# A change to a kernel

A Trainium2 kernel in raw Bass. Each change is traced through the code before it is run; then its result is given, and at the end why.

## The inputs

The reference program's inputs, by name, type and shape:

~~~text
x: float32 [8, 512, 256]
cond_1024: float32 [8, 256]
L0_cond_Wx: float32 [256, 1024]
L0_cond_Wh: float32 [256, 1024]
L0_cond_b: float32 [1024]
L1_cond_w_W: float32 [512, 512]
L1_cond_w_b: float32 [512]
L1_cond_wx_W: float32 [256, 256]
L1_cond_wx_b: float32 [256]
L1_cond_wh_W: float32 [256, 256]
L1_cond_wh_b: float32 [256]
~~~

## The kernel

This version passes the check below. Lines that stand in the diff are not repeated here, as marked.

~~~python
import concourse.bass as bass
from concourse import mybir
from contextlib import ExitStack
def recurrent_layers(nc, x, state0, wx0, wh0, b0, wx1, wh1, b1, out):
    F32 = mybir.dt.float32
    F16 = mybir.dt.float16
    ALU = mybir.AluOpType
    ACT = mybir.ActivationFunctionType
    AX = mybir.AxisListType
    P = 128
    STEPS = 512
    B = 8
    K = 2
    S = K * B
    PART = 2
    SP = K * PART * B
    CH = 4
    CHUNK = CH * S
# ... lines 19 to 26 stand in the diff
    ctx = ExitStack()
    with ctx:
        def sb(name, shape, dt=F32):
            return ctx.enter_context(nc.sbuf_tensor(name, shape, dt))
        def sem(name):
            return ctx.enter_context(nc.semaphore(name))
        xs = sb("xs", [P, STEPS * S])
        stage = sb("stage", [P, 2 * K * (M0 + M1) * P])
        WCOLS = {"wx0": M0 * P, "wh0": M0 * P, "wx1": M1 * P, "wh1": M1 * P}
        wparts = {n: sb(n + "_parts", [P, PART, K, c], F16) for n, c in WCOLS.items()}
        NB = M0 + 8
        bias = sb("bias", [P, NB])
        bias_hi = sb("bias_hi", [P, NB], F16)
        bias_lo = sb("bias_lo", [P, NB], F16)
        bias_mv = sb("bias_mv", [P, NB, CH, PART, B], F16)
        ones = sb("ones", [P, P])
        ident = sb("ident", [P, P], F16)
        cond = sb("cond", [P, S])
        x_parts = sb("x_parts", [P, 2, CH, K, PART, B], F16)
        x1_parts = sb("x1_parts", [P, 2, CH, K, PART, B], F16)
        h0_parts = sb("h0_parts", [P, K, PART, B], F16)
        h1_parts = sb("h1_parts", [P, K, PART, B], F16)
# ... lines 49 to 63 stand in the diff
        fresh = sb("fresh", [P, S])
        t_mem = sb("t_mem", [P, S])
        new = sb("new", [P, S])
# ... lines 67 to 80 stand in the diff
        ident_set, ident_ready = sem("ident_set"), sem("ident_ready")
# ... lines 82 to 99 stand in the diff
            at += K * c
        def staged(n):
            return stage[:, STAGE_AT[n]:STAGE_AT[n] + K * WCOLS[n]].rearrange("p (k c) -> p k c", k=K)
        SPLITS = [
            ("wx0", 0, 3 * K * P, WS / 2), ("wx0", 3 * K * P, 4 * K * P, WS),
            ("wh0", 0, 3 * K * P, WS / 4), ("wh0", 3 * K * P, 4 * K * P, WS / 2),
            ("wx1", 0, 2 * K * P, WS / 2), ("wx1", 2 * K * P, 3 * K * P, WS),
            ("wh1", 0, 3 * K * P, WS / 4),
        ]
        DONE = {n: 1 + max(i for i, s in enumerate(SPLITS) if s[0] == n) for n in WCOLS}
        FIRST = 16
        block = ctx.enter_context(nc.Block())
        LOOP_FROM, LOOP_TO = 2 * BODY, STEPS - BODY
        def slots(eng, slot):
            for t in range(LOOP_FROM):
                slot(0, 0, t)
            with eng.Fori(LOOP_FROM // BODY, LOOP_TO // BODY, 1) as turn:
                base, base_c = eng.snap(turn * BODY), eng.snap(turn * (BODY // CH))
                for t in range(BODY):
                    slot(base, base_c, t)
            for t in range(LOOP_TO, STEPS + LAG + 1):
# ... lines 121 to 126 stand in the diff
                return a[:, lo:hi]
            sp.dma_start(staged("wx0"), wx0).then_inc(dma_w["wx0"], 16)
            sp.dma_start(xs[:, 0:FIRST * S], rows(x, 0, FIRST * S)).then_inc(dma_x0, 16)
            sp.dma_start(staged("wh0"), wh0).then_inc(dma_w["wh0"], 16)
            sp.dma_start(staged("wx1"), wx1).then_inc(dma_w["wx1"], 16)
            sp.dma_start(staged("wh1"), wh1).then_inc(dma_w["wh1"], 16)
            sp.dma_start(xs[:, FIRST * S:], rows(x, FIRST * S, STEPS * S)).then_inc(dma_x, 16)
            W = BODY * S
            with sp.Fori(0, STEPS // BODY, 1) as n:
                sp.wait_ge(out_ready, n * 2 + 2)
                sp.dma_start(out[:, bass.ds(n * W, W)], xs[:, bass.ds(n * W, W)]).then_inc(out_stored, 16)
            sp.wait_ge(out_stored, 16 * (STEPS // BODY))
        @block.gpsimd
        def _(pool):
            pool.dma_start(cond[:, :], state0).then_inc(dma_small, 16)
            pool.dma_start(bias[:, 0:M0], b0).then_inc(dma_small, 16)
            pool.dma_start(bias[:, M0:NB], b1).then_inc(dma_small, 16)
            pool.memset(ones[:, :], WS).then_inc(ident_set, 1)
            pool.wait_ge(ident_set, 1)
            pool.affine_select(out=ident[:, :], in_=ones[:, :], compare_op=ALU.is_equal, fill=0.0,
# ... lines 147 to 181 stand in the diff
            V.tensor_scalar_mul(h1_half[:, :], cond[:, :], VS).then_inc(state_hi, 1)
            for lo, hi, f in ((0, 6, WS / 2), (6, 8, WS), (8, 14, WS / 2), (14, 16, WS)):
                ins = V.tensor_scalar_mul(bias_hi[:, lo:hi], bias[:, lo:hi], f)
            ins.then_inc(bias_split, 1)
            dve.wait_ge(state_hi, 1)
            for h in (h0_parts, h1_parts):
                V.scalar_tensor_tensor(out=parts(h, 1), in0=c3, scalar=2 * VS, in1=parts(h, 0),
                                       op0=ALU.mult, op1=ALU.subtract).then_inc(state_ready, 1)
            dve.wait_ge(bias_split, 1)
            for lo, hi, f in ((0, 6, WS / 2), (6, 8, WS), (8, 14, WS / 2), (14, 16, WS)):
                ins = V.scalar_tensor_tensor(out=bias_lo[:, lo:hi], in0=bias[:, lo:hi], scalar=f,
                                             in1=bias_hi[:, lo:hi], op0=ALU.mult, op1=ALU.subtract)
            ins.then_inc(bias_split, 1)
            dve.wait_ge(bias_split, 2)
            for q, src in ((0, bias_hi), (1, bias_lo)):
                for s in range(CH):
                    ins = V.tensor_copy(bias_mv[:, :, s, q, :], src[:, :].unsqueeze(2).to_broadcast([P, NB, B]))
            ins.then_inc(bias_ready, 1)
            def low(i):
                n, lo, hi, f = SPLITS[i]
                dve.wait_ge(hi_ready, i + 1)
                for k in range(K):
# ... lines 204 to 224 stand in the diff
                low(i)
            dve.wait_ge(dma_x, 16)
            def slot(base, b4, t):
                n = when(base, t)
                u = t - LAG
# ... lines 230 to 315 stand in the diff
                                           scalar=1 / (2 * VS), in1=here, op0=ALU.mult, op1=ALU.add).then_inc(out_ready, 1)
# ... lines 317 to 366 stand in the diff
            pe.wait_ge(bias_ready, 1)
# ... lines 368 to 374 stand in the diff
            def slot(base, b4, t):
# ... lines 376 to 406 stand in the diff
    import numpy as np
    import concourse.bacc as bacc
    from concourse import mybir as _mybir
    from concourse.bass_utils import run_bass_kernel_spmd
    n, steps, d = x.shape
    p, k = 128, d // 128
    def matrix(w):
        w = np.asarray(w)
        return np.ascontiguousarray(w.reshape(k, p, -1).transpose(1, 0, 2))
    def column(b):
        return np.asarray(b).reshape(-1, p).T
    w_W = np.asarray(L1_cond_w_W)
    arrays = {
        "x": np.ascontiguousarray(np.asarray(x).reshape(n, steps, k, p).transpose(3, 1, 2, 0)).reshape(p, -1),
        "state0": np.ascontiguousarray(np.asarray(cond_1024).reshape(n, k, p).transpose(2, 1, 0)).reshape(p, -1),
        "wx0": matrix(L0_cond_Wx), "wh0": matrix(L0_cond_Wh),
        "b0": np.ascontiguousarray(column(L0_cond_b)),
        "wx1": matrix(np.concatenate([w_W[:d], np.asarray(L1_cond_wx_W)], axis=1)),
        "wh1": matrix(np.concatenate([w_W[d:], np.asarray(L1_cond_wh_W)], axis=1)),
        "b1": np.ascontiguousarray(np.concatenate(
            [column(L1_cond_w_b), column(L1_cond_wh_b), column(L1_cond_wx_b)], axis=1)),
    }
    nc = bacc.Bacc("TRN2", target_bir_lowering=False, num_devices=1)
    args = [nc.dram_tensor(name, a.shape, _mybir.dt.float32, kind="ExternalInput").ap() for name, a in arrays.items()]
    out = nc.dram_tensor("out", [p, steps * k * n], _mybir.dt.float32, kind="ExternalOutput").ap()
    recurrent_layers(nc, *args, out)
    r = run_bass_kernel_spmd(nc, [arrays], core_ids=[0])
    got = np.asarray(r.results[0]["out"]).reshape(p, steps, k, n)
    return np.ascontiguousarray(got.transpose(3, 1, 2, 0)).reshape(n, steps, d)
~~~

## The check

Each version is built for the chip and then run in the instruction-level simulator with its race detector on. The run must end, and the outputs must be finite and agree with the reference within bounds. A version can fail by a data race, a semaphore race, a deadlock, NaN or inf, wrong values, a read of memory that it has not written, or a refusal by the build. The simulator fills memory that was never written with NaN and refuses most reads of bytes that still belong to an earlier tile. The race detector takes semaphore waits and drains, with what follows from them, as order. Queue order serves between TensorE's matmuls and transposes, except in the row-tile case below; on another engine it does not order a compute instruction's write after an earlier compute instruction's read, whatever the distance. It also counts as data races, when nothing orders them, two engines on one PSUM bank and 32-partition quadrant, reads included; two matmuls from different row tiles of one tiling mode into one bank and quadrant; and two Pool instructions in which different Q7 cores both read or both write the same 16 partitions, the cores being counted from each operand's start partition. A wait on an engine's compute instruction covers its earlier compute instructions. Most reads of SBUF or PSUM bytes last written under another tensor's name are refused, padding included.

## Change 1, to the kernel above

~~~diff
--- before.py
+++ after.py
@@ -19,8 +19,8 @@
     BODY = 2 * CH
     LAG = BODY
     M0, M1 = 8, 6
-    IFG = [0, 1, 2, 3, 6, 7]
-    OG = [4, 5]
+    GI, F, O = [6, 7, 0, 1], [2, 3], [4, 5]
+    HID, OUT, CAND, MEM = [0, 1], [2, 3], [4, 5], [4, 5]
     VS = 64.0
     WS = 64.0
     ACC = VS * WS
@@ -49,15 +49,22 @@
         h0_all = sb("h0_all", [P, BODY, S])
         h1_all = sb("h1_all", [P, BODY, S])
         h1_half = sb("h1_half", [P, S])
-        z_ifg = sb("z_ifg", [P, 3 * S])
+        z_gi = sb("z_gi", [P, 2 * S])
+        z_f = sb("z_f", [P, S])
         z_o = sb("z_o", [P, S])
-        cell = sb("cell", [P, 4 * S])
+        gi = sb("gi", [P, 2 * S])
+        t_f = sb("t_f", [P, S])
+        t_o = sb("t_o", [P, S])
+        o_gate = sb("o_gate", [P, S])
+        added = sb("added", [P, S])
+        kept = sb("kept", [P, S])
+        cell = sb("cell", [P, S])
+        t_cell = sb("t_cell", [P, S])
+        z_hid = sb("z_hid", [P, S])
+        z_cand = sb("z_cand", [P, S])
+        z_out = sb("z_out", [P, S])
+        t_hid = sb("t_hid", [P, S])
         t_out = sb("t_out", [P, S])
-        o_gate = sb("o_gate", [P, S])
-        prod = sb("prod", [P, 2 * S])
-        t_cell = sb("t_cell", [P, S])
-        z_1 = sb("z_1", [P, 3 * S])
-        t_1 = sb("t_1", [P, 2 * S])
         gated = sb("gated", [P, S])
         mem = sb("mem", [P, S])
         keep = sb("keep", [P, S])
@@ -67,14 +74,17 @@
         xm = sb("xm", [P, 2, CH, S])
         def bank(name):
             return ctx.enter_context(nc.psum_tensor(name, [P, 512], F32))
-        pI = [bank(f"p_ifg{i}") for i in range(2)]
-        pO = [bank(f"p_o{i}") for i in range(2)]
-        pG = [bank(f"p_gates1_{i}") for i in range(2)]
-        pX = [bank(f"p_xm{i}") for i in range(2)]
-        def cols(t, tiles):
-            return t[:, 0:CH * tiles * PART * B].rearrange("p (t m q b) -> p t m q b", t=CH, m=tiles, q=PART)
-        vI, vO = [cols(t, 6) for t in pI], [cols(t, 2) for t in pO]
-        vG, vX = [cols(t, 6) for t in pG], [cols(t, 2) for t in pX]
+        WIDTH = CH * PART * B
+        b_gi = [bank(f"b_gi_out_mem{i}") for i in range(2)]
+        b_f = [bank(f"b_f_cand{i}") for i in range(2)]
+        b_o = [bank(f"b_o{i}") for i in range(2)]
+        b_hid = [bank(f"b_hid{i}") for i in range(2)]
+        def cols(banks, first, tiles):
+            return [t[:, first * WIDTH:(first + tiles) * WIDTH]
+                    .rearrange("p (t m q b) -> p t m q b", t=CH, m=tiles, q=PART) for t in banks]
+        s_gi, s_out, s_mem = cols(b_gi, 0, 4), cols(b_gi, 4, 2), cols(b_gi, 6, 2)
+        s_f, s_cand = cols(b_f, 0, 2), cols(b_f, 2, 2)
+        s_o, s_hid = cols(b_o, 0, 2), cols(b_hid, 0, 2)
         dma_x0, dma_x, dma_small = sem("dma_x0"), sem("dma_x"), sem("dma_small")
         dma_w = {n: sem("dma_" + n) for n in WCOLS}
         out_stored = sem("out_stored")
@@ -82,18 +92,19 @@
         hi_ready, lo_ready = sem("hi_ready"), sem("lo_ready")
         bias_split, bias_ready = sem("bias_split"), sem("bias_ready")
         state_hi, state_ready = sem("state_hi"), sem("state_ready")
-        h0_ready = sem("h0_ready")
-        ifg_summed, o_summed = sem("ifg_summed"), sem("o_summed")
-        z_ifg_ready, z_o_ready = sem("z_ifg_ready"), sem("z_o_ready")
-        ifg_ready, o_ready, cell_tanh = sem("ifg_ready"), sem("o_ready"), sem("cell_tanh")
-        prod_ready, cell_ready, o_gate_ready, h0_full = sem("prod_ready"), sem("cell_ready"), sem("o_gate_ready"), sem("h0_full")
-        h1_ready = sem("h1_ready")
-        g1_summed, z1_ready, t1_ready = sem("g1_summed"), sem("z1_ready"), sem("t1_ready")
-        gated_ready, mem_ready, fresh_ready, mem_tanh = sem("gated_ready"), sem("mem_ready"), sem("fresh_ready"), sem("mem_tanh")
-        new_ready, h1_full = sem("new_ready"), sem("h1_full")
+        h0_ready, h0_whole = sem("h0_ready"), sem("h0_whole")
+        gi_summed, f_summed, o_summed = sem("gi_summed"), sem("f_summed"), sem("o_summed")
+        z_gi_ready, z_f_ready, z_o_ready = sem("z_gi_ready"), sem("z_f_ready"), sem("z_o_ready")
+        gi_ready, f_ready, t_o_ready, cell_tanh = sem("gi_ready"), sem("f_ready"), sem("t_o_ready"), sem("cell_tanh")
+        kept_ready, cell_ready = sem("kept_ready"), sem("cell_ready")
+        h1_ready, h1_whole = sem("h1_ready"), sem("h1_whole")
+        hid_summed, cand_summed, out_summed = sem("hid_summed"), sem("cand_summed"), sem("out_summed")
+        z_hid_ready, z_cand_ready, z_out_ready = sem("z_hid_ready"), sem("z_cand_ready"), sem("z_out_ready")
+        t_hid_ready, t_out_ready, mem_tanh = sem("t_hid_ready"), sem("t_out_ready"), sem("mem_tanh")
+        gated_ready, mem_ready, new_ready = sem("gated_ready"), sem("mem_ready"), sem("new_ready")
         x_hi, x_split, x_used = sem("x_hi"), sem("x_split"), sem("x_used")
         x1_ready, x1_hi, x1_split, x1_used = sem("x1_ready"), sem("x1_hi"), sem("x1_split"), sem("x1_used")
-        xm_summed, xm_ready, out_ready = sem("xm_summed"), sem("xm_ready"), sem("out_ready")
+        mem_summed, out_ready = sem("mem_summed"), sem("out_ready")
         STAGE_AT, at = {}, 0
         for n, c in WCOLS.items():
             STAGE_AT[n] = at
@@ -121,6 +132,10 @@
                 slot(0, 0, t)
         def when(base, t):
             return None if not isinstance(base, int) else t
+        def chunk_of(c0, c):
+            return xs[:, bass.ds(c0 * CHUNK + c * CHUNK, CHUNK)]
+        def pair(t, par, q):
+            return t[:, par].rearrange("p t k q b -> p q (t k) b")[:, q]
         @block.sync
         def _(sp):
             def rows(a, lo, hi):
@@ -147,35 +162,75 @@
                                base=0, pattern=[[-1, P]], channel_multiplier=1).then_inc(ident_ready, 1)
         @block.scalar
         def _(act):
+            def x_high(c, b4):
+                act.activation(pair(x_parts, c % 2, 0), chunk_of(b4, c).rearrange("p (a b) -> p a b", b=B),
+                               ACT.Copy, scale=VS).then_inc(x_hi, 1)
+            act.wait_ge(dma_x0, 16)
+            for c in range(2):
+                x_high(c, 0)
             for n, lo, hi, f in SPLITS:
                 act.wait_ge(dma_w[n], 16)
                 act.activation(wparts[n][:, 0, :, lo:hi], staged(n)[:, :, lo:hi], ACT.Copy, scale=f).then_inc(hi_ready, 1)
+            def tanh(out_, in_, scale, done):
+                act.activation(out_[:, :], in_[:, :], ACT.Tanh, scale=scale).then_inc(done, 1)
             def slot(base, b4, t):
                 n = when(base, t)
                 u = t - LAG
+                c, tt = t // CH, t % CH
+                l0 = n is None or n < STEPS
+                l1 = n is None or LAG <= n < STEPS + LAG
                 if n is None or LAG < n <= STEPS + LAG:
                     act.wait_ge(mem_ready, base + u)
-                    act.activation(t_mem[:, :], mem[:, :], ACT.Tanh, scale=1 / ACC).then_inc(mem_tanh, 1)
-                if n is None or n < STEPS:
-                    act.wait_ge(z_ifg_ready, base + t + 1)
-                    act.activation(cell[:, 0:3 * S], z_ifg[:, :], ACT.Tanh, scale=1 / ACC).then_inc(ifg_ready, 1)
+                    tanh(t_mem, mem, 1 / ACC, mem_tanh)
+                if l0:
+                    act.wait_ge(z_gi_ready, base + t + 1)
+                    tanh(gi, z_gi, 1 / ACC, gi_ready)
+                    act.wait_ge(z_f_ready, base + t + 1)
+                    tanh(t_f, z_f, 1 / ACC, f_ready)
                     act.wait_ge(z_o_ready, base + t + 1)
-                    act.activation(t_out[:, :], z_o[:, :], ACT.Tanh, scale=1 / ACC).then_inc(o_ready, 1)
+                    tanh(t_o, z_o, 1 / ACC, t_o_ready)
+                    act.wait_ge(t_o_ready, base + t + 1)
+                    act.activation(o_gate[:, :], t_o[:, :], ACT.Copy, bias=VS, scale=VS)
+                if l1:
+                    act.wait_ge(z_hid_ready, base + u + 1)
+                    tanh(t_hid, z_hid, 1 / ACC, t_hid_ready)
+                if l0:
                     act.wait_ge(cell_ready, base + t + 1)
-                    act.activation(t_cell[:, :], cell[:, 3 * S:4 * S], ACT.Tanh, scale=0.5).then_inc(cell_tanh, 1)
-                if n is None or LAG <= n < STEPS + LAG:
-                    act.wait_ge(z1_ready, base + u + 1)
-                    act.activation(t_1[:, :], z_1[:, 0:2 * S], ACT.Tanh, scale=1 / ACC).then_inc(t1_ready, 1)
+                    tanh(t_cell, cell, 0.5, cell_tanh)
+                if l1:
+                    if n is None or n > LAG:
+                        act.wait_ge(h1_whole, base + u)
+                        act.activation(h1_half[:, :], h1_all[:, (t - 1) % BODY, :], ACT.Copy, scale=0.5)
+                    act.wait_ge(z_out_ready, base + u + 1)
+                    tanh(t_out, z_out, 1 / ACC, t_out_ready)
+                    act.wait_ge(t_out_ready, base + u + 1)
+                    act.activation(fresh[:, :], t_out[:, :], ACT.Copy, bias=VS, scale=-VS)
+                if tt == 1 and (n is None or c + 2 < STEPS // CH):
+                    act.wait_ge(x_used, b4 + c + 1)
+                    x_high(c + 2, b4)
+                if tt == 0 and (n is None or 1 <= c <= STEPS // CH):
+                    if n is None or c > 2:
+                        act.wait_ge(x1_used, b4 + c - 2)
+                    act.wait_ge(x1_ready, b4 + c)
+                    act.activation(pair(x1_parts, (c - 1) % 2, 0), chunk_of(b4, c - 1).rearrange("p (a b) -> p a b", b=B),
+                                   ACT.Copy, scale=VS).then_inc(x1_hi, 1)
             slots(act, slot)
         @block.vector
         def _(dve):
             V = nc.vector
             def parts(t, q):
                 return t.rearrange("p k q b -> p q k b")[:, q]
-            def split_state(values, dst, full, full_sem, ready):
-                raise NotImplementedError
+            def add_parts(z, sums, done):
+                V.tensor_reduce(z.rearrange("p (m b) -> p m b", b=B), sums.rearrange("p m q b -> p m b q"),
+                                AX.X, ALU.add).then_inc(done, 1)
+            def heads(t):
+                return t.rearrange("p (k b) -> p k b", k=K)
+            def one_plus(o, t, by, done=None):
+                ins = V.scalar_tensor_tensor(out=o[:, :], in0=t, scalar=1.0, in1=by, op0=ALU.add, op1=ALU.mult)
+                if done is not None:
+                    ins.then_inc(done, 1)
             dve.wait_ge(dma_small, 48)
-            V.memset(cell[:, 3 * S:4 * S], 0.0)
+            V.memset(cell[:, :], 0.0)
             c3 = cond[:, :].rearrange("p (k b) -> p k b", k=K)
             V.tensor_scalar_mul(parts(h0_parts, 0), c3, 2 * VS)
             V.tensor_scalar_mul(parts(h1_parts, 0), c3, 2 * VS)
@@ -204,21 +259,12 @@
                     ins = V.scalar_tensor_tensor(out=wparts[n][:, 1, k, lo:hi], in0=staged(n)[:, k, lo:hi], scalar=f,
                                                  in1=wparts[n][:, 0, k, lo:hi], op0=ALU.mult, op1=ALU.subtract)
                 ins.then_inc(lo_ready, 1)
-            def chunk_of(c0, c):
-                return xs[:, bass.ds(c0 * CHUNK + c * CHUNK, CHUNK)]
-            def pair(t, par, q):
-                return t[:, par].rearrange("p t k q b -> p q (t k) b")[:, q]
-            def x_high(c, b4):
-                V.tensor_scalar_mul(pair(x_parts, c % 2, 0), chunk_of(b4, c).rearrange("p (a b) -> p a b", b=B),
-                                    VS).then_inc(x_hi, 1)
             def x_low(c, b4):
                 dve.wait_ge(x_hi, b4 + c + 1)
                 V.scalar_tensor_tensor(out=pair(x_parts, c % 2, 1),
                                        in0=chunk_of(b4, c).rearrange("p (a b) -> p a b", b=B), scalar=VS,
                                        in1=pair(x_parts, c % 2, 0), op0=ALU.mult, op1=ALU.subtract).then_inc(x_split, 1)
             dve.wait_ge(dma_x0, 16)
-            for c in range(2):
-                x_high(c, 0)
             for c in range(2):
                 x_low(c, 0)
             for i in range(len(SPLITS)):
@@ -230,86 +276,79 @@
                 i0, i1 = t % BODY, (t - 1) % BODY
                 c, tt = t // CH, t % CH
                 l0 = n is None or n < STEPS
-                if n is None or LAG < n <= STEPS + LAG:
+                l1 = n is None or LAG <= n < STEPS + LAG
+                tail = n is None or LAG < n <= STEPS + LAG
+                more_x = n is None or c + 2 < STEPS // CH
+                have_x1 = n is None or 1 <= c <= STEPS // CH
+                g0, g1 = c % 2, (c - LAG // CH) % 2
+                if tail:
                     dve.wait_ge(mem_tanh, base + u)
-                    dve.wait_ge(fresh_ready, base + u)
                     V.tensor_tensor(new[:, :], fresh[:, :], t_mem[:, :], ALU.mult).then_inc(new_ready, 1)
                     dve.wait_ge(new_ready, base + u)
-                    n3 = new[:, :].rearrange("p (k b) -> p k b", k=K)
-                    k3 = keep[:, :].rearrange("p (k b) -> p k b", k=K)
-                    V.tensor_tensor(parts(h1_parts, 0), n3, k3, ALU.add)
-                    V.tensor_tensor(h1_all[:, i1, :], new[:, :], keep[:, :], ALU.add).then_inc(h1_full, 1)
-                    dve.wait_ge(h1_full, base + u)
-                    a3 = h1_all[:, i1, :].rearrange("p (k b) -> p k b", k=K)
-                    V.tensor_tensor(parts(h1_parts, 1), a3, parts(h1_parts, 0), ALU.subtract).then_inc(h1_ready, 1)
-                    V.tensor_scalar_mul(h1_half[:, :], h1_all[:, i1, :], 0.5)
-                if l0:
-                    dve.wait_ge(ifg_summed, base + t + 1)
-                    V.tensor_reduce(z_ifg[:, :].rearrange("p (m b) -> p m b", b=B),
-                                    vI[c % 2][:, tt].rearrange("p m q b -> p m b q"), AX.X, ALU.add).then_inc(z_ifg_ready, 1)
+                    V.tensor_tensor(parts(h1_parts, 0), heads(new[:, :]), heads(keep[:, :]), ALU.add)
+                    V.tensor_tensor(h1_all[:, i1, :], new[:, :], keep[:, :], ALU.add).then_inc(h1_whole, 1)
+                if l0:
+                    dve.wait_ge(gi_summed, base + t + 1)
+                    add_parts(z_gi[:, :], s_gi[g0][:, tt], z_gi_ready)
+                if tail:
+                    dve.wait_ge(h1_whole, base + u)
+                    V.tensor_tensor(parts(h1_parts, 1), heads(h1_all[:, i1, :]), parts(h1_parts, 0),
+                                    ALU.subtract).then_inc(h1_ready, 1)
+                if l0:
+                    dve.wait_ge(f_summed, base + t + 1)
+                    add_parts(z_f[:, :], s_f[g0][:, tt], z_f_ready)
                     dve.wait_ge(o_summed, base + t + 1)
-                    V.tensor_reduce(z_o[:, :].rearrange("p (m b) -> p m b", b=B),
-                                    vO[c % 2][:, tt].rearrange("p m q b -> p m b q"), AX.X, ALU.add).then_inc(z_o_ready, 1)
-                    dve.wait_ge(ifg_ready, base + t + 1)
-                    V.scalar_tensor_tensor(out=prod[:, :], in0=cell[:, 0:2 * S], scalar=1.0, in1=cell[:, 2 * S:4 * S],
-                                           op0=ALU.add, op1=ALU.mult).then_inc(prod_ready, 1)
-                    dve.wait_ge(prod_ready, base + t + 1)
-                    V.scalar_tensor_tensor(out=cell[:, 3 * S:4 * S], in0=prod[:, S:2 * S], scalar=0.5, in1=prod[:, 0:S],
+                    add_parts(z_o[:, :], s_o[g0][:, tt], z_o_ready)
+                    dve.wait_ge(gi_ready, base + t + 1)
+                    one_plus(added, gi[:, S:2 * S], gi[:, 0:S])
+                    dve.wait_ge(f_ready, base + t + 1)
+                    one_plus(kept, t_f[:, :], cell[:, :], kept_ready)
+                if tt == 3 and have_x1:
+                    dve.wait_ge(mem_summed, b4 + c)
+                    V.tensor_reduce(xm[:, (c - 1) % 2].rearrange("p t (m b) -> p (t m) b", b=B),
+                                    s_mem[(c - 1) % 2].rearrange("p t m q b -> p (t m) b q"), AX.X, ALU.add)
+                if l1:
+                    dve.wait_ge(hid_summed, base + u + 1)
+                    add_parts(z_hid[:, :], s_hid[g1][:, tt], z_hid_ready)
+                if l0:
+                    dve.wait_ge(kept_ready, base + t + 1)
+                    V.scalar_tensor_tensor(out=cell[:, :], in0=kept[:, :], scalar=0.5, in1=added[:, :],
                                            op0=ALU.mult, op1=ALU.add).then_inc(cell_ready, 1)
-                if n is None or LAG <= n < STEPS + LAG:
-                    dve.wait_ge(g1_summed, base + u + 1)
-                    V.tensor_reduce(z_1[:, :].rearrange("p (m b) -> p m b", b=B),
-                                    vG[(c + LAG // CH) % 2][:, tt].rearrange("p m q b -> p m b q"), AX.X,
-                                    ALU.add).then_inc(z1_ready, 1)
-                if l0:
-                    dve.wait_ge(o_ready, base + t + 1)
-                    V.tensor_scalar(o_gate[:, :], t_out[:, :], VS, VS, ALU.mult, ALU.add).then_inc(o_gate_ready, 1)
+                if l1:
+                    dve.wait_ge(cand_summed, base + u + 1)
+                    add_parts(z_cand[:, :], s_cand[g1][:, tt], z_cand_ready)
+                    dve.wait_ge(out_summed, base + u + 1)
+                    add_parts(z_out[:, :], s_out[g1][:, tt], z_out_ready)
+                    dve.wait_ge(z_cand_ready, base + u + 1)
+                    dve.wait_ge(t_hid_ready, base + u + 1)
+                    one_plus(gated, t_hid[:, :], z_cand[:, :], gated_ready)
+                if l0:
                     dve.wait_ge(cell_tanh, base + t + 1)
-                    dve.wait_ge(o_gate_ready, base + t + 1)
-                    V.tensor_tensor(parts(h0_parts, 0), o_gate[:, :].rearrange("p (k b) -> p k b", k=K),
-                                    t_cell[:, :].rearrange("p (k b) -> p k b", k=K), ALU.mult)
-                    V.tensor_tensor(h0_all[:, i0, :], o_gate[:, :], t_cell[:, :], ALU.mult).then_inc(h0_full, 1)
-                    dve.wait_ge(h0_full, base + t + 1)
-                    V.tensor_tensor(parts(h0_parts, 1), h0_all[:, i0, :].rearrange("p (k b) -> p k b", k=K),
-                                    parts(h0_parts, 0), ALU.subtract).then_inc(h0_ready, 1)
-                if n is None or LAG <= n < STEPS + LAG:
-                    dve.wait_ge(t1_ready, base + u + 1)
-                    V.scalar_tensor_tensor(out=gated[:, :], in0=t_1[:, 0:S], scalar=1.0, in1=z_1[:, 2 * S:3 * S],
-                                           op0=ALU.add, op1=ALU.mult).then_inc(gated_ready, 1)
+                    V.tensor_tensor(parts(h0_parts, 0), heads(o_gate[:, :]), heads(t_cell[:, :]), ALU.mult)
+                    V.tensor_tensor(h0_all[:, i0, :], o_gate[:, :], t_cell[:, :], ALU.mult).then_inc(h0_whole, 1)
+                if l1:
                     dve.wait_ge(gated_ready, base + u + 1)
-                    if tt == 0:
-                        dve.wait_ge(xm_ready, b4 + c - 1)
                     V.tensor_tensor(mem[:, :], gated[:, :], xm[:, c % 2, tt, :], ALU.add).then_inc(mem_ready, 1)
-                    V.scalar_tensor_tensor(out=keep[:, :], in0=t_1[:, S:2 * S], scalar=1.0, in1=h1_half[:, :],
-                                           op0=ALU.add, op1=ALU.mult)
-                    V.tensor_scalar(fresh[:, :], t_1[:, S:2 * S], -VS, VS, ALU.mult, ALU.add).then_inc(fresh_ready, 1)
-                more_x = n is None or c + 2 < STEPS // CH
-                if tt == 0 and more_x:
-                    dve.wait_ge(x_used, b4 + c + 1)
-                    x_high(c + 2, b4)
-                if tt == 1 and more_x:
+                if l0:
+                    dve.wait_ge(h0_whole, base + t + 1)
+                    V.tensor_tensor(parts(h0_parts, 1), heads(h0_all[:, i0, :]), parts(h0_parts, 0),
+                                    ALU.subtract).then_inc(h0_ready, 1)
+                if l1:
+                    dve.wait_ge(t_out_ready, base + u + 1)
+                    one_plus(keep, t_out[:, :], h1_half[:, :])
+                here = chunk_of(b4, c - 1) if have_x1 else None
+                if tt == 0 and have_x1:
+                    V.scalar_tensor_tensor(out=here, in0=h0_all[:, ((c - 1) % 2) * CH:((c - 1) % 2 + 1) * CH, :].rearrange("p t s -> p (t s)"),
+                                           scalar=1 / (2 * VS), in1=here, op0=ALU.mult, op1=ALU.add).then_inc(x1_ready, 1)
+                if tt == 1 and have_x1:
+                    dve.wait_ge(x1_hi, b4 + c)
+                    V.scalar_tensor_tensor(out=pair(x1_parts, (c - 1) % 2, 1), in0=here.rearrange("p (a b) -> p a b", b=B),
+                                           scalar=VS, in1=pair(x1_parts, (c - 1) % 2, 0), op0=ALU.mult,
+                                           op1=ALU.subtract).then_inc(x1_split, 1)
+                if tt == 2 and more_x:
                     x_low(c + 2, b4)
-                if n is None or 1 <= c <= STEPS // CH:
-                    here = chunk_of(b4, c - 1)
-                    if tt == 0:
-                        V.scalar_tensor_tensor(out=here, in0=h0_all[:, ((c - 1) % 2) * CH:((c - 1) % 2 + 1) * CH, :].rearrange("p t s -> p (t s)"),
-                                               scalar=1 / (2 * VS), in1=here, op0=ALU.mult, op1=ALU.add).then_inc(x1_ready, 1)
-                        dve.wait_ge(x1_ready, b4 + c)
-                        if n is None or c > 2:
-                            dve.wait_ge(x1_used, b4 + c - 2)
-                        V.tensor_scalar_mul(pair(x1_parts, (c - 1) % 2, 0), here.rearrange("p (a b) -> p a b", b=B),
-                                            VS).then_inc(x1_hi, 1)
-                    if tt == 1:
-                        dve.wait_ge(x1_hi, b4 + c)
-                        V.scalar_tensor_tensor(out=pair(x1_parts, (c - 1) % 2, 1), in0=here.rearrange("p (a b) -> p a b", b=B),
-                                               scalar=VS, in1=pair(x1_parts, (c - 1) % 2, 0), op0=ALU.mult,
-                                               op1=ALU.subtract).then_inc(x1_split, 1)
-                    if tt == 3:
-                        dve.wait_ge(xm_summed, b4 + c)
-                        V.tensor_reduce(xm[:, (c - 1) % 2].rearrange("p t (m b) -> p (t m) b", b=B),
-                                        vX[(c - 1) % 2].rearrange("p t m q b -> p (t m) b q"), AX.X, ALU.add).then_inc(xm_ready, 1)
                 last = n is not None and n == STEPS + LAG
-                if (tt == 3 and (n is None or 3 <= c)) or last:
+                if (tt == 2 and (n is None or 3 <= c)) or last:
                     d = c - 3
                     here = chunk_of(b4, d)
                     V.scalar_tensor_tensor(out=here, in0=h1_all[:, (d % 2) * CH:(d % 2 + 1) * CH, :].rearrange("p t s -> p (t s)"),
@@ -317,50 +356,35 @@
             slots(dve, slot)
         @block.tensor
         def _(pe):
-            def mm(o, w, m, rhs, start=False):
+            def mm(o, w, rhs, start=False):
                 return nc.tensor.matmul(o, w, rhs, start=start, stop=True, skip_group_check=True)
             def tile(n, q, k, m):
                 return wparts[n][:, q, k, m * P:(m + 1) * P]
-            def xbias(o, col, start):
-                return mm(o, ident[:, :], 0, bias_mv[:, col].rearrange("p t q b -> p t (q b)"), start)
-            def chunk_cols(v, m):
-                return v[:, :, m].rearrange("p t q b -> p t (q b)")
-            def input_work(c):
-                par = c % 2
-                out_of = [(vI[par], j, m) for j, m in enumerate(IFG)] + [(vO[par], j, m) for j, m in enumerate(OG)]
-                for v, j, m in out_of:
-                    yield lambda v=v, j=j, m=m: xbias(chunk_cols(v, j), m, j == 0)
+            def first_layer(par):
+                return [(s_gi[par], j, "gi", m, m) for j, m in enumerate(GI)] + \
+                       [(s_f[par], j, "f", m, m) for j, m in enumerate(F)] + \
+                       [(s_o[par], j, "o", m, m) for j, m in enumerate(O)]
+            def second_layer(par):
+                return [(s_mem[par], j, "gi", m, M0 + 6 + j) for j, m in enumerate(MEM)] + \
+                       [(s_out[par], j, "gi", m, M0 + m) for j, m in enumerate(OUT)] + \
+                       [(s_hid[par], j, "hid", m, M0 + m) for j, m in enumerate(HID)] + \
+                       [(s_cand[par], j, "f", None, M0 + m) for j, m in enumerate(CAND)]
+            def inputs(rows, matrix, values, begun):
+                for sums, j, in_bank, m, b in rows:
+                    o = sums[:, :, j].rearrange("p t q b -> p t (q b)")
+                    ins = mm(o, ident[:, :], bias_mv[:, b].rearrange("p t q b -> p t (q b)"), in_bank not in begun)
+                    begun.add(in_bank)
+                    if m is None:
+                        continue
                     for q in range(PART):
                         for k in range(K):
-                            yield lambda v=v, j=j, m=m, q=q, k=k: mm(
-                                chunk_cols(v, j), tile("wx0", q, k, m), m,
-                                x_parts[:, par, :, k].rearrange("p t q b -> p t (q b)"))
-            def input_work_1(c, tiles):
-                par = c % 2
-                for what, j in tiles:
-                    v = vX[par] if what == "xm" else vG[par]
-                    col = M0 + 6 + j if what == "xm" else M0 + j
-                    yield lambda v=v, j=j, col=col: xbias(chunk_cols(v, j), col, j == 0)
-                    if what == "hW":
-                        continue
-                    m = 4 + j if what == "xm" else j
-                    for q in range(PART):
-                        for k in range(K):
-                            yield lambda v=v, j=j, m=m, q=q, k=k: mm(
-                                chunk_cols(v, j), tile("wx1", q, k, m), m,
-                                x1_parts[:, par, :, k].rearrange("p t q b -> p t (q b)"))
-            XM = [("xm", 0), ("xm", 1)]
-            G1 = [("gates", 0), ("gates", 1), ("gates", 2), ("gates", 3), ("hW", 4), ("hW", 5)]
-            def issue(work):
-                ins = None
-                for w in work:
-                    ins = w()
+                            ins = mm(o, tile(matrix, q, k, m), values[:, :, k].rearrange("p t q b -> p t (q b)"))
                 return ins
-            def recurrent(v, tiles, n, h):
+            def recurrent(sums, tiles, matrix, h):
                 for j, m in enumerate(tiles):
                     for q in range(PART):
                         for k in range(K):
-                            ins = mm(v[:, j].rearrange("p q b -> p (q b)"), tile(n, q, k, m), m,
+                            ins = mm(sums[:, j].rearrange("p q b -> p (q b)"), tile(matrix, q, k, m),
                                      h[:, k].rearrange("p q b -> p (q b)"))
                 return ins
             pe.wait_ge(ident_ready, 1)
@@ -368,7 +392,7 @@
             pe.wait_ge(hi_ready, DONE["wx0"])
             pe.wait_ge(lo_ready, DONE["wx0"])
             pe.wait_ge(x_split, 1)
-            issue(input_work(0)).then_inc(x_used, 1)
+            inputs(first_layer(0), "wx0", x_parts[:, 0], set()).then_inc(x_used, 1)
             pe.wait_ge(hi_ready, len(SPLITS))
             pe.wait_ge(lo_ready, len(SPLITS))
             pe.wait_ge(state_ready, 2)
@@ -376,31 +400,35 @@
                 n = when(base, t)
                 u = t - LAG
                 c, tt = t // CH, t % CH
+                g0, g1 = c % 2, (c - LAG // CH) % 2
                 if n is None or n < STEPS:
                     if n != 0:
                         pe.wait_ge(h0_ready, base + t)
-                    recurrent(vI[c % 2][:, tt], IFG, "wh0", h0_parts).then_inc(ifg_summed, 1)
-                    recurrent(vO[c % 2][:, tt], OG, "wh0", h0_parts).then_inc(o_summed, 1)
+                    recurrent(s_gi[g0][:, tt], GI, "wh0", h0_parts).then_inc(gi_summed, 1)
+                    recurrent(s_f[g0][:, tt], F, "wh0", h0_parts).then_inc(f_summed, 1)
+                    recurrent(s_o[g0][:, tt], O, "wh0", h0_parts).then_inc(o_summed, 1)
                 if n is None or LAG <= n < STEPS + LAG:
                     if n != LAG:
                         pe.wait_ge(h1_ready, base + u)
-                    recurrent(vG[c % 2][:, tt], range(M1), "wh1", h1_parts).then_inc(g1_summed, 1)
-                if n is None or c + 1 < STEPS // CH:
-                    work = list(input_work(c + 1))
-                    if tt == 0:
-                        pe.wait_ge(x_split, b4 + c + 2)
-                        issue(work[:20])
-                    if tt == 1:
-                        issue(work[20:]).then_inc(x_used, 1)
+                    recurrent(s_hid[g1][:, tt], HID, "wh1", h1_parts).then_inc(hid_summed, 1)
+                    if n is None or n < STEPS:
+                        pe.wait_ge(z_f_ready, base + t + 1)
+                    recurrent(s_cand[g1][:, tt], CAND, "wh1", h1_parts).then_inc(cand_summed, 1)
+                    recurrent(s_out[g1][:, tt], OUT, "wh1", h1_parts).then_inc(out_summed, 1)
+                more = n is None or c + 1 < STEPS // CH
+                other = (c + 1) % 2
+                if more and tt == 0:
+                    pe.wait_ge(x_split, b4 + c + 2)
+                    inputs(first_layer(other)[:4], "wx0", x_parts[:, other], set())
+                if more and tt == 1:
+                    inputs(first_layer(other)[4:], "wx0", x_parts[:, other], {"gi"}).then_inc(x_used, 1)
                 if n is None or 1 <= c <= STEPS // CH:
+                    rows = second_layer(other)
                     if tt == 2:
                         pe.wait_ge(x1_split, b4 + c)
-                        if n is None or c > 2:
-                            pe.wait_ge(xm_ready, b4 + c - 2)
-                        issue(input_work_1(c - 1, XM)).then_inc(xm_summed, 1)
-                        issue(input_work_1(c - 1, G1[:2]))
+                        inputs(rows[:4], "wx1", x1_parts[:, other], {"gi"} if more else set()).then_inc(mem_summed, 1)
                     if tt == 3:
-                        issue(input_work_1(c - 1, G1[2:])).then_inc(x1_used, 1)
+                        inputs(rows[4:], "wx1", x1_parts[:, other], {"f"} if more else set()).then_inc(x1_used, 1)
             slots(pe, slot)
 def kernel(x, cond_1024, L0_cond_Wx, L0_cond_Wh, L0_cond_b, L1_cond_w_W, L1_cond_w_b,
            L1_cond_wx_W, L1_cond_wx_b, L1_cond_wh_W, L1_cond_wh_b):
~~~

### Trace

1. Diff, in order.
   - Gate lists are renamed to GI, F, O and HID, OUT, CAND, MEM.
   - The combined SBUF tiles become separate z_*, t_*, gi, added, kept and cell.
   - PSUM becomes b_gi, b_f, b_o and b_hid, two banks each, with s_* column views.
   - Semaphores are renamed; xm_ready, fresh_ready, o_gate_ready and h0_full/h1_full go, and the whole/z/t semaphores arrive.
   - `chunk_of` and `pair` move outward.
   - ScalarE takes over x_high, the x1 high part, o_gate, fresh and h1_half.
   - VectorE is reordered, with out_ready at tt==2.
   - TensorE gets `inputs` with a `begun` set and a wait on z_f_ready.

2. Space and shapes. WIDTH = 4·2·8 = 64. b_gi holds 4+2+2 tiles = 512 fp32, exactly 2 KiB; b_f uses 256 columns, b_o and b_hid 128 each. Eight banks in all. z_gi is 2S = 32 = 4·8 and z_f is 16 = 2·8, matching `add_parts`. SBUF growth is a few hundred bytes.

3. Gate algebra. GI = [6,7,0,1], so `one_plus(added, gi[:, S:2 * S], gi[:, 0:S])` is (1+tanh i)·tanh g, the old prod[0:S]. kept is (1+tanh f)·cell, the old prod[S:2S]. The old z_1 order was tiles 0..5: hid 0-1, out 2-3, cand 4-5, as in the new lists. MEM uses wx1 tiles 4,5 with bias M0+6+j, as before; CAND has bias only and no wx1. fresh = VS − VS·t and o_gate = VS·t + VS, matching the formulas removed from VectorE. An ACTIVATE takes an immediate scale and bias, so the Copy forms compute these.

4. Written-bits with shared banks. Does a `start` clear a live group? At chunk c, tt==0, `first_layer(other)[:4]` starts b_gi[other]. That bank's mem columns were filled at chunk c−2, tt==2 and read at c−2, tt==3; its gi/out columns were last used in chunk c−1. All are dead. At tt==2, mem and out run with begun {"gi"}: their bits are clear, so the bias overwrites and sets them, then wx1 adds. At tt==1 f and o start; at tt==3 hid starts and cand does not. For c=127 and 128, `more` is false, so set() makes mem start gi and cand start f. Neither `other` bank is then live: at c=128, bank 1's first layer ended at n=511. The Trainium skill says first_mm clears the whole bank's bits, not data; one start per bank per chunk fits that.

5. PE writes against DVE reads of one bank. g1 = (c−2)%2 = g0, so cand shares b_f[g0] with f being read. `pe.wait_ge(z_f_ready, base + t + 1)` precedes cand; z_gi is reduced earlier on VectorE, so the same wait frees b_gi[g0] for out. hid has its own bank. In slot t+1, gi waits h0_ready ≥ t+1, incremented after z_cand and z_out of slot t. From n=512 there is no first layer, but h1_ready(u) is raised in the new slot after the previous slot's reduces.

6. The xm read lost xm_ready. At tt==3 VectorE reads s_mem[(c−1)%2] in b_gi[other], after mem_summed ≥ c (one increment per chunk from c=1, on the last out matmul). TensorE at tt==3 writes b_hid[other] and b_f[other], while its recurrent writes use g0. The next write to b_gi[other] is slot tt==0 of c+1, behind h0_ready (or h1_ready in the tail). Ordered.

7. xm on VectorE itself. It is written at t=7 and read by mem at t=8. At t=7, `cell_ready` follows xm, and VectorE waits cell_tanh, which waits on cell_ready. In later slots it waits z_cand_ready. Both cover xm.

8. ScalarE lost VectorE's dma_x wait. x_high(4) at c=2 reads xs columns from 256, the second DMA. ScalarE itself waits only dma_x0. But every slot that runs `x_high` waits z_gi_ready before it, and VectorE executes `dve.wait_ge(dma_x, 16)` before its slots, so the first z_gi_ready already carries that order.

9. x buffers. x_high(c+2) at tt==1 waits x_used ≥ c+1: one initial increment plus one per chunk means inputs(c) has finished. x_low at tt==2 waits x_hi ≥ c+3. TensorE wants x_split ≥ c+2 at tt==0, produced at chunk c−1, tt==2 (c=0: prologue). x1_hi waits x1_used ≥ c−2, meaning chunk c−3 is consumed, and x1_ready ≥ c; VectorE's low part waits x1_hi ≥ c, which also orders it behind its own xs write.

10. Values without an increment. o_gate: VectorE waits cell_tanh, issued later on ScalarE. fresh: VectorE waits mem_tanh of the next slot, also later. h1_half: keep waits t_out_ready, later than the Copy; its overwrite waits h1_whole(u), after the previous keep. added: covered by kept_ready. keep is read next slot behind `new_ready`, a later instruction, and rewritten only after h1_whole has covered its reads.

11. Same-engine write after read. t_o and t_out are read by ScalarE Copies, then rewritten next slot. Between lie cell_tanh → VectorE → z_gi_ready for t_o, and mem_tanh → VectorE → z_out_ready for t_out. cell is rewritten after kept_ready, and ScalarE's read of it is passed by cell_tanh. z_cand: gated_ready. z_o: cell_tanh. h0_parts is overwritten after o_summed; h1_parts after the prior out_summed.

12. Cycles? Slot t: TensorE gi,f,o → VectorE z_gi,z_f,z_o → ScalarE tanhs → cell. TensorE pauses for z_f, whose VectorE predecessors need only this slot's mem_tanh, taken from the previous slot's `mem`, and this slot's gi/f sums. VectorE's z_hid precedes ScalarE's t_hid, and its cell write precedes t_cell. End-of-slot waits (x1_ready, x1_hi, mem_summed) point to an earlier or same-slot producer that needs nothing later. No cycle.

13. Output. tt==2 for c=3..129 gives 127 increments, plus `last` at n=520 with d=127: 128. SP's largest wait is 63·2+2 = 128. At c=d+3, tt==2, h1_all for chunk d was finished at tt==0, and its half is not yet overwritten.

14. Each new semaphore has one producing engine. Forecast: a pass. The riskiest access is cand and out written into banks that VectorE has just reduced; `pe.wait_ge(z_f_ready, base + t + 1)` closes it within the slot, and h0_ready closes it between slots.

Verdict before the run: it passes the check (chance of passing: 88 in 100).

### Result

The version passed the check.

## Why change 1 passed

A near version failed with a data race:

~~~text
PsumBankConflict: PSUM bank conflict (core 0): PE WRITE(b_gi_out_mem0) and the earlier DVE READ(b_gi_out_mem0) both use PSUM bank 0, partitions 0-31, and nothing orders them: the earlier instruction is DVE instruction #115 and engine PE is only synchronized with DVE instructions through #114.
Prior Instruction I-1051 : DVE TensorReduce wait:S[mem_summed]>=1 out=[dt.float32@xm_set:[[128, 128], [1, 64]]] in=[dt.float32@b_gi_out_mem0_set+384:[[512, 128], [16, 8], [1, 8], [8, 2]]] op=AluOpType.add axis=AxisListType.X 
[cut]
~~~

From that version to this one:

~~~diff
--- before.py
+++ after.py
@@ -304,4 +304,8 @@
                     dve.wait_ge(f_ready, base + t + 1)
                     one_plus(kept, t_f[:, :], cell[:, :], kept_ready)
+                if tt == 3 and have_x1:
+                    dve.wait_ge(mem_summed, b4 + c)
+                    V.tensor_reduce(xm[:, (c - 1) % 2].rearrange("p t (m b) -> p (t m) b", b=B),
+                                    s_mem[(c - 1) % 2].rearrange("p t m q b -> p (t m) b q"), AX.X, ALU.add)
                 if l1:
                     dve.wait_ge(hid_summed, base + u + 1)
@@ -344,8 +348,4 @@
                 if tt == 2 and more_x:
                     x_low(c + 2, b4)
-                if tt == 3 and have_x1:
-                    dve.wait_ge(mem_summed, b4 + c)
-                    V.tensor_reduce(xm[:, (c - 1) % 2].rearrange("p t (m b) -> p (t m) b", b=B),
-                                    s_mem[(c - 1) % 2].rearrange("p t m q b -> p (t m) b q"), AX.X, ALU.add)
                 last = n is not None and n == STEPS + LAG
                 if (tt == 2 and (n is None or 3 <= c)) or last:
~~~

It could most easily have broken at the `xm` reduce, which reads `s_mem` in a `b_gi` bank that TensorE writes in the next slot. `xm_ready` is gone, so TensorE waits on nothing raised by the reduce itself.

Run t=7 (c=1, tt=3): VectorE reads `s_mem[0]` in `b_gi[0]`. At t=8, c=2 and g0=0, so `recurrent(s_gi[g0][:, tt], GI, "wh0", h0_parts)` writes that bank after only `pe.wait_ge(h0_ready, base + t)`, value 8. The eighth `h0_ready` increment is on the `parts(h0_parts, 1)` subtract of t=7. In the passing version the reduce stands earlier on VectorE, and by the check's rule a wait on an engine's compute instruction covers its earlier compute instructions.

The near version put the reduce after that subtract. Its message shows it: the reduce, with `wait:S[mem_summed]>=1`, is #115, and PE is synchronized only through #114. At t=7 the subtract stands directly before it there. The message does not print the PE instruction; likely it is that matmul.

The deciding rule, two engines on one PSUM bank and quadrant, stands in the message and on the Trainium skill's PSUM page. The kernel before the change kept xm sums in `pX`, with `pe.wait_ge(xm_ready, b4 + c - 2)` before refilling them.

The trace in hindsight. The forecast was right. Step 6 decided it: it found the lost `xm_ready`, the right bank and the next write "behind h0_ready". It did not say that the reduce precedes the subtract that raises `h0_ready`; the near version has the same wait and fails, so that VectorE order is the missing reason.

Step 2 is false: "SBUF growth is a few hundred bytes". The removed tile lines total 16·S = 256 fp32 per partition and the added ones also 16·S = 256, so growth in declared sizes is 0.

Step 12 counts `mem_summed` among the end-of-slot waits. In this version VectorE waits for it in mid-slot, before the `z_hid` reduce; only the near version has it near the end of the slot. The conclusion about cycles stands, since its producer is in the slot before.

Step 14 names cand and out as riskiest, while the near version broke at mem. The simulator pass settles the doubts over written bits, the dropped semaphores and cycles for this check only; a chip run is not run.

To carry over. When a change moves sums into a PSUM bank shared with another group and drops their semaphore, check that the evacuating read stands before the instruction whose increment the bank's next TensorE writer waits for.
